# A change to a kernel

A Trainium2 kernel in raw Bass. Each change is traced through the code before it is run; then its result is given, and at the end why.

## The inputs

From the reference program:

~~~python
kernel_name = 'mk_seq_postln_d1_jaxref_r8_59e7ca'
~~~

The reference program's inputs, by name, type and shape:

~~~text
L0_attn_x: float32 [32, 256, 128]
L0_attn_W_in: float32 [512, 128]
L0_attn_conv_w: float32 [256, 1, 4]
L0_attn_conv_b: float32 [256]
L0_attn_W_x: float32 [33, 256]
L0_attn_A_log: float32 [256, 16]
L0_attn_D_param: float32 [256]
L0_attn_W_dt: float32 [256, 1]
L0_attn_b_dt: float32 [256]
L0_attn_W_out: float32 [128, 256]
L0_ffn_w1_w: float32 [512, 128]
L0_ffn_w1_s: float32 [512]
L0_ffn_w2_w: float32 [512, 128]
L0_ffn_w2_s: float32 [512]
L0_ffn_h1_w: float32 [512, 512]
L0_ffn_h1_s: float32 [512]
L0_ffn_h2_w: float32 [512, 512]
L0_ffn_h2_s: float32 [512]
L0_ffn_w3_w: float32 [128, 512]
L0_ffn_w3_s: float32 [128]
~~~

## The kernel

This version passes the check below. Parts that the changes do not touch are left out, as marked.

~~~python
from contextlib import ExitStack
import numpy as np
import concourse.bass as bass
from concourse import mybir
F32 = mybir.dt.float32
ALU = mybir.AluOpType
ACT = mybir.ActivationFunctionType
P = 128
SEQS, SEQ, DM = 32, 256, 128
DI, NS, TAPS = 256, 16, 4
NC = DI // P
HID = 512
NH = HID // P
TB = 512
NT = TB // P
PER = TB // SEQ
NB = SEQS * SEQ // TB
SN, SD = 8, 16
NG = NS // SN
GT = 4
GROUPS = NG * DI // SD // GT
TILES = GROUPS * GT
STEPS = TILES // 2
HALF = STEPS // NC
PARITIES = 2
LOADS = NC * PARITIES
SLOTS = 3
DA_RING = 8
H_PAIRS = 4
P_PAIRS = 4
AHEAD = 6
EPS = 1e-5
CW, CB, DP, WD, BD = 0, 4, 5, 6, 7
CHP = 8
def states_of(k):
    return (0, 0, 1, 1, 1, 1, 0, 0)[k]
def build(nc, xT, xtok, win, wx, chp, alog, cwrow, sel, wout, w1, w2, h1, h2, w3, scales, w3s, ident_in, out):
    with ExitStack() as ctx:
        def sb(name, shape, dt=F32):
            return ctx.enter_context(nc.sbuf_tensor(name, shape, dt))
        def ps(name, shape):
            return ctx.enter_context(nc.psum_tensor(name, shape, F32))
        def sem(name):
            return ctx.enter_context(nc.semaphore(name))
# ... lines 45 to 72 left out
        xdr = sb("xdr", [P, SLOTS, GT, TB])
# ... lines 74 to 85 left out
        yo = r2
# ... lines 87 to 90 left out
        scr_rows = nc.dram_tensor("scr_rows", [2, 2 * NS, TB], F32, kind="Internal").ap()
        scr_dt = nc.dram_tensor("scr_dt", [2, NC, PARITIES, SD, GT, TB], F32, kind="Internal").ap()
        scr_xd = nc.dram_tensor("scr_xd", [2, NC, PARITIES, SD, GT, TB], F32, kind="Internal").ap()
        U = [ps(f"U{i}", [P, TB]) for i in range(2)]
        X = ps("X", [P, TB])
        Y = [ps(f"Y{c}", [P, TB]) for c in range(NC)]
        G = [ps(f"G{i}", [P, TB]) for i in range(3)]
# ... lines 98 to 104 left out
        s_ip, s_conv, s_xs = sem("s_ip"), sem("s_conv"), sem("s_xs")
        s_z, s_zc, s_zs = sem("s_z"), sem("s_zc"), sem("s_zs")
        s_pr, s_rows, s_store = sem("s_pr"), sem("s_rows"), sem("s_store")
        s_b = [sem(f"s_b{g}") for g in range(NG)]
        s_c = [[sem(f"s_c{par}{g}") for g in range(NG)] for par in range(2)]
        s_dtb, s_pre, s_soft, s_dt, s_xd = sem("s_dtb"), sem("s_pre"), sem("s_soft"), sem("s_dt"), sem("s_xd")
# ... lines 111 to 113 left out
        s_xdr = [sem(f"s_xdr{i}") for i in range(SLOTS)]
        s_X, s_start = sem("s_X"), sem("s_start")
        s_dA, s_u, s_h, s_p, s_y = sem("s_dA"), sem("s_u"), sem("s_h"), sem("s_p"), sem("s_y")
# ... lines 117 to 119 left out
        s_ga, s_sg, s_up, s_upc, s_hid = sem("s_ga"), sem("s_sg"), sem("s_up"), sem("s_upc"), sem("s_hid")
        s_h1, s_g1, s_h2, s_g2, s_w3 = sem("s_h1"), sem("s_g1"), sem("s_h2"), sem("s_g2"), sem("s_w3")
        s_w3t, s_r2t = sem("s_w3t"), sem("s_r2t")
        s_cent1, s_cent2 = sem("s_cent1"), sem("s_cent2")
        s_r2, s_l2, s_rs2, s_yo, s_out = sem("s_r2"), sem("s_l2"), sem("s_rs2"), sem("s_yo"), sem("s_out")
        def halves(x):
            return x.rearrange("p (s t) -> p s t", s=PER)
        def flat(x):
            return x.rearrange("p a b -> p (a b)")
        def tile_of(x, t):
            return x[:, t * P:(t + 1) * P]
        G0, G1, G2, Y0, Y1 = G[0][:], G[1][:], G[2][:], Y[0][:], Y[1][:]
        BROWS0, BDT0 = U[1][:], G2
        BROWS, BDT = G1, G2
        BZ = G2
        BOUT, BX1, BW3 = Y1, Y1, G0
        BGATE = (G2, G1, Y1, G2)
        BUP = (Y1, G2, G1, G0)
        BH1 = (G0, G1, G2, G0)
        BH2 = (G1, G2, G0, G1)
        BLAST = (U[0][:], U[1][:], X[:], Y0)
        def bank_in(b, c):
            return (G0, G1)[c] if b < 2 else Y0
        def rows_of(b, t):
            return scr_rows[b % 2, :, t * P:(t + 1) * P]
        def load_of(k):
            c, i = divmod(k, GROUPS // NC)
            return c, i % PARITIES, i < PARITIES
        def group_no(b, c, e):
            return LOADS * b + PARITIES * c + e
        def slot_of(b, k):
            c, e, _ = load_of(k)
            return group_no(b, c, e) % SLOTS
        def rounds(run):
            for j in range(NB + 2):
                run(j, j < NB, j + 2 < NB, j + 1 < NB, 1 <= j <= NB, j >= 2)
        block = ctx.enter_context(nc.Block())
        @block.sync
        def _(sp):
            def load_xT(b):
                sp.dma_start(xT_sb[:], xT[:, bass.ts(b, TB)]).then_inc(s_xT, 16)
            def store_rows(b, ts):
                for t in ts:
                    sp.dma_start(rows_of(b, t), rows[t * 2 * NS:(t + 1) * 2 * NS, :]).then_inc(s_store, 16)
            def spread_C(b, gs):
                for g in gs:
                    piece = scr_rows[b % 2, NS + g * SN:NS + (g + 1) * SN, :]
                    sp.dma_start(crep[:, b % 2, g, :], piece.unsqueeze(1).to_broadcast([SN, SD, TB])).then_inc(s_c[b % 2][g], 16)
            def spread_B(b, g):
                if b > 0:
                    sp.wait_ge(s_X, 3 * b - g)
                piece = scr_rows[b % 2, g * SN:(g + 1) * SN, :]
                sp.dma_start(brep[:, g, :], piece.unsqueeze(1).to_broadcast([SN, SD, TB])).then_inc(s_b[g], 16)
            def store_steps(b, c, scr, x, s_stored):
                to = scr[b % 2, c].rearrange("e d q t -> q (e d) t")
                sp.dma_start(to, x[:, c, :]).then_inc(s_stored[c], 16)
            def spread_steps(b, c, e, scr, o, s_o):
                slot = group_no(b, c, e) % SLOTS
                piece = scr[b % 2, c, e].rearrange("d q t -> d (q t)")
                sp.dma_start(flat(o[:, slot, :, :]), piece.unsqueeze(0).to_broadcast([SN, SD, GT * TB])).then_inc(s_o[slot], 16)
            load_xT(0)
            sp.dma_start(flat(wc[:]), cwrow.to_broadcast([P, TAPS * DI])).then_inc(s_cw, 16)
# ... lines 182 to 185 left out
            sp.dma_start(wout_sb[:], wout.rearrange("(c p) m -> p c m", p=P)).then_inc(s_weights, 16)
            sp.wait_ge(s_rows, 1)
            store_rows(0, range(0, NT, 2))
            sp.wait_ge(s_store, 16 * NT)
            spread_B(0, 0)
            spread_C(0, (0,))
            sp.wait_ge(s_dt, 1)
            store_steps(0, 0, scr_dt, dts, s_dts)
            sp.wait_ge(s_xd, 1)
            store_steps(0, 0, scr_xd, xds, s_xds)
            sp.wait_ge(s_dts[0], 16)
            spread_steps(0, 0, 0, scr_dt, dtr, s_dtr)
            sp.wait_ge(s_xds[0], 16)
            spread_steps(0, 0, 0, scr_xd, xdr, s_xdr)
            spread_steps(0, 0, 1, scr_dt, dtr, s_dtr)
            spread_steps(0, 0, 1, scr_xd, xdr, s_xdr)
            spread_B(0, 1)
            spread_C(0, (1,))
            sp.wait_ge(s_z, 2)
            load_xT(1)
            sp.wait_ge(s_dt, 2)
            store_steps(0, 1, scr_dt, dts, s_dts)
            sp.wait_ge(s_xd, 2)
            store_steps(0, 1, scr_xd, xds, s_xds)
            sp.wait_ge(s_dts[1], 16)
            spread_steps(0, 1, 0, scr_dt, dtr, s_dtr)
            sp.wait_ge(s_xds[1], 16)
            spread_steps(0, 1, 0, scr_xd, xdr, s_xdr)
            sp.dma_start(w1_sb[:], w1).then_inc(s_weights, 16)
            sp.dma_start(w2_sb[:], w2).then_inc(s_weights, 16)
            sp.dma_start(h1_sb[:], h1.rearrange("(c p) m -> p c m", p=P)).then_inc(s_weights, 16)
            sp.dma_start(h2_sb[:], h2.rearrange("(c p) m -> p c m", p=P)).then_inc(s_weights, 16)
            sp.dma_start(w3_sb[:], w3.rearrange("(c p) m -> p c m", p=P)).then_inc(s_weights, 16)
            sp.dma_start(w3s_sb, w3s.to_broadcast([P, DM])).then_inc(s_weights, 16)
            def run(j, scan, intake, front, back, tail):
                I, A, F, T = j + 2, j + 1, j - 1, j - 2
                if scan and j > 0:
                    sp.wait_ge(s_u, TILES * j)
                    spread_steps(j, 1, 0, scr_xd, xdr, s_xdr)
                if front and back:
                    sp.wait_ge(s_rows, A + 1)
                    store_rows(A, range(NT))
                if scan:
                    sp.wait_ge(s_dA, TILES * j + 3 * GT)
                    spread_steps(j, 1, 1, scr_dt, dtr, s_dtr)
                    if back:
                        sp.wait_ge(s_r1, F + 1)
                    sp.dma_start(xtok_sb[:], xtok[bass.ts(j, TB), :].rearrange("(t p) m -> p t m", p=P)).then_inc(s_xtok, 16)
                if front and back:
                    sp.wait_ge(s_store, 16 * NT * (A + 1))
                    spread_C(A, (0, 1))
                    spread_B(A, 1)
                if intake:
                    sp.wait_ge(s_ip, 2 * A + 2)
                    sp.wait_ge(s_z, 2 * A + 2)
                    load_xT(I)
                if scan and not back:
                    sp.wait_ge(s_u, TILES * j + 3 * GT)
                    spread_steps(j, 1, 1, scr_xd, xdr, s_xdr)
                    sp.wait_ge(s_rows, A + 1)
                    store_rows(A, range(NT))
                    sp.wait_ge(s_store, 16 * NT * (A + 1))
                    spread_C(A, (0, 1))
                    spread_B(A, 1)
                if front:
                    sp.wait_ge(s_dt, 2 * A + 1)
                    store_steps(A, 0, scr_dt, dts, s_dts)
                    sp.wait_ge(s_xd, 2 * A + 1)
                    store_steps(A, 0, scr_xd, xds, s_xds)
                if scan and back:
                    sp.wait_ge(s_u, TILES * j + 3 * GT)
                    spread_steps(j, 1, 1, scr_xd, xdr, s_xdr)
                if front:
                    sp.wait_ge(s_dts[0], 16 * (A + 1))
                    sp.wait_ge(s_dA, TILES * j + 4 * GT)
                    spread_steps(A, 0, 0, scr_dt, dtr, s_dtr)
                    sp.wait_ge(s_dt, 2 * A + 2)
                    store_steps(A, 1, scr_dt, dts, s_dts)
                    sp.wait_ge(s_xds[0], 16 * (A + 1))
                    sp.wait_ge(s_u, TILES * j + 4 * GT)
                    spread_steps(A, 0, 0, scr_xd, xdr, s_xdr)
                    sp.wait_ge(s_xd, 2 * A + 2)
                    store_steps(A, 1, scr_xd, xds, s_xds)
                    spread_B(A, 0)
                if tail:
                    sp.wait_ge(s_yo, T + 1)
                    sp.dma_start(out[bass.ts(T, TB), :].rearrange("(t p) m -> p t m", p=P), yo[:]).then_inc(s_out, 16)
                if front:
                    sp.wait_ge(s_dA, TILES * j + 7 * GT)
                    spread_steps(A, 0, 1, scr_dt, dtr, s_dtr)
                    sp.wait_ge(s_u, TILES * j + 7 * GT)
                    spread_steps(A, 0, 1, scr_xd, xdr, s_xdr)
                    sp.wait_ge(s_dts[1], 16 * (A + 1))
                    sp.wait_ge(s_dA, TILES * A)
                    spread_steps(A, 1, 0, scr_dt, dtr, s_dtr)
                    sp.wait_ge(s_xds[1], 16 * (A + 1))
            rounds(run)
            sp.wait_ge(s_out, 16 * NB)
        @block.gpsimd
        def _(pool):
            def add_dt(b, c):
                pool.wait_ge(s_soft, 4 * b - 4 + 2 * c + 2)
                nc.gpsimd.tensor_tensor(dts[:, c, :], dts[:, c, :], soft[:, c, :], ALU.add).then_inc(s_dt, 1)
            def times_dt(b, c):
                pool.wait_ge(s_dt, 2 * b + 1 + c)
                pool.wait_ge(s_xs, 2 * b + 1 + c)
                if b > 0:
                    pool.wait_ge(s_xds[c], 16 * b)
                nc.gpsimd.tensor_tensor(xds[:, c, :], dts[:, c, :], xs[:, b % 2, c, :], ALU.mult).then_inc(s_xd, 1)
            def output_term(b, v):
                g = states_of(v // 2)
                if v in (0, HALF // 2):
                    pool.wait_ge(s_c[b % 2][g], 16 * (b // 2 + 1))
                if v >= P_PAIRS or b > 0:
                    pool.wait_ge(s_y, GROUPS * b + (v - P_PAIRS) // 2 + 1)
                pool.wait_ge(s_h, TILES * b + 2 * v + 2)
                hs, qs = 2 * (v % H_PAIRS), 2 * (v % P_PAIRS)
                nc.gpsimd.tensor_tensor(pb[:, qs:qs + 2, :], hb[:, hs:hs + 2, :],
                                        crep[:, b % 2, g:g + 1, :].to_broadcast([P, 2, TB]), ALU.mult).then_inc(s_p, 1)
            def rsqrt(mv, ve, rs, s_l, s_rs, b):
                pool.wait_ge(s_l, 2 * b + 2)
                nc.gpsimd.tensor_tensor(ve[:], mv[:, :, 1], eps[:], ALU.add).then_inc(s_rs, 1)
                pool.wait_ge(s_rs, 2 * b + 1)
                nc.gpsimd.tensor_tensor(rs[:], ve[:], mhalf[:], ALU.pow).then_inc(s_rs, 1)
            def normalise(o, r, mv, ve, rs, s_l, s_rs, s_cent, s_o, b):
                rsqrt(mv, ve, rs, s_l, s_rs, b)
                nc.gpsimd.tensor_tensor(o[:], r[:], mv[:, :, 0:1].to_broadcast([P, NT, DM]), ALU.subtract).then_inc(s_cent, 1)
                pool.wait_ge(s_rs, 2 * b + 2)
                pool.wait_ge(s_cent, b + 1)
                nc.gpsimd.tensor_tensor(o[:], o[:], rs[:].unsqueeze(2).to_broadcast([P, NT, DM]), ALU.mult).then_inc(s_o, 1)
            nc.gpsimd.memset(mhalf[:], -0.5).then_inc(s_zero, 1)
            nc.gpsimd.memset(eps[:], EPS).then_inc(s_zero, 1)
# ... lines 318 to 321 left out
                nc.gpsimd.tensor_tensor(part, part, win_sb[:, c * P:(c + 1) * P].unsqueeze(1).to_broadcast([P, TAPS, P]), ALU.mult).then_inc(s_wc1, 1)
            pool.wait_ge(s_soft0, 4)
            pool.wait_ge(s_dt, 1)
            nc.gpsimd.tensor_tensor(dts[:, 1, :], dts[:, 1, :], soft[:, 1, :], ALU.add).then_inc(s_dt, 1)
            pool.wait_ge(s_xd, 1)
            times_dt(0, 1)
            def run(j, scan, intake, front, back, tail):
                I, A, F, T = j + 2, j + 1, j - 1, j - 2
                for v in range(STEPS):
                    if v == 4 and back:
                        rF = r1[:, F % 2, :, :]
                        normalise(rF, rF, mv1, ve1, rs1, s_l1, s_rs1, s_cent1, s_x1, F)
                    if v == 10 and tail:
                        if j == NB + 1:
                            rsqrt(mv2, ve2, rs2, s_l2, s_rs2, T)
                            continue
                        normalise(yo, r2, mv2, ve2, rs2, s_l2, s_rs2, s_cent2, s_yo, T)
                    if v in (7, 8) and back:
                        for m in range(2 * (v - 7), 2 * (v - 7) + 2):
                            pool.wait_ge(s_sg, 4 * F + 1 + m)
                            pool.wait_ge(s_upc, 4 * F + 1 + m)
                            nc.gpsimd.tensor_tensor(hid[:, m, :], hid[:, m, :], up[:, m, :], ALU.mult).then_inc(s_hid, 1)
                    if v == (5 if back else 9) and front:
                        add_dt(A, 0)
                        times_dt(A, 0)
                    if v == (6 if back else 11) and front:
                        add_dt(A, 1)
                    if v == (9 if back else 12) and front:
                        times_dt(A, 1)
                    if scan:
                        output_term(j, v)
            rounds(run)
        @block.scalar
        def _(act):
            def decay(b, u):
                k, q = divmod(u, GT)
                c, e, fresh = load_of(k)
                slot = slot_of(b, k)
                if fresh and q == 0:
                    act.wait_ge(s_dtr[slot], 16 * (group_no(b, c, e) // SLOTS + 1))
                if u >= DA_RING or b > 0:
                    act.wait_ge(s_h, TILES * b + u - DA_RING + 1)
                nc.scalar.activation(halves(dA[:, u % DA_RING, :])[:, :, 1:SEQ], halves(dtr[:, slot, q, :])[:, :, 1:SEQ],
                                     ACT.Exp, scale=negA[:, u:u + 1]).then_inc(s_dA, 1)
            def fill_X(b, i):
                g = i % 2
                if i < 2:
                    act.wait_ge(s_b[g], 16 * (b + 1))
                if b > 0 or i > 0:
                    act.wait_ge(s_u, TILES * b + (0, 2 * GT, 6 * GT)[i])
                nc.scalar.activation(X[:], brep[:, g, :], ACT.Copy).then_inc(s_X, 1)
            def copy_conv(b, c):
                act.wait_ge(s_ip, 2 * b + 1 + c)
                nc.scalar.activation(conv[:, c, :], bank_in(b, c), ACT.Identity, bias=chp_sb[:, c, CB:CB + 1]).then_inc(s_conv, 1)
            def silu_conv(b, c):
                act.wait_ge(s_conv, 2 * b + 1 + c)
                nc.scalar.activation(xs[:, b % 2, c, :], conv[:, c, :], ACT.Silu).then_inc(s_xs, 1)
            def copy_z(b, c):
                act.wait_ge(s_z, 2 * b + 1 + c)
                nc.scalar.activation(zs[:, b % 2, c, :], BZ, ACT.Copy).then_inc(s_zc, 1)
            def silu_z(b):
                act.wait_ge(s_zc, 2 * b + 2)
                z = flat(zs[:, b % 2, :, :])
                nc.scalar.activation(z, z, ACT.Silu).then_inc(s_zs, 1)
            def copy_rows(b):
                act.wait_ge(s_pr, b + 1)
                if b > 0:
                    act.wait_ge(s_store, 16 * NT * b)
                nc.scalar.activation(rows[:], (BROWS if b else BROWS0)[:, 0:P], ACT.Copy).then_inc(s_rows, 1)
            def softplus(b, c):
                act.wait_ge(s_dtb, b + 1)
                act.wait_ge(s_dts[c], 16 * b)
                act.wait_ge(s_xd, 2 * b - 1 + c)
                for f, o in ((ACT.Abs, soft), (ACT.Relu, dts)):
                    nc.scalar.activation(o[:, c, :], BDT, f, bias=chp_sb[:, c, BD:BD + 1],
                                         scale=chp_sb[:, c, WD:WD + 1]).then_inc(s_pre, 1)
                act.wait_ge(s_pre, 4 * b - 4 + 2 * c + 2)
                nc.scalar.activation(soft[:, c, :], soft[:, c, :], ACT.Exp, scale=-1.0).then_inc(s_soft, 1)
                act.wait_ge(s_soft, 4 * b - 4 + 2 * c + 1)
                nc.scalar.activation(soft[:, c, :], soft[:, c, :], ACT.Ln, bias=1.0).then_inc(s_soft, 1)
            def softplus_part(c, f):
                o = soft if f == ACT.Abs else dts
                nc.scalar.activation(o[:, c, :], BDT0, f, bias=chp_sb[:, c, BD:BD + 1],
                                     scale=chp_sb[:, c, WD:WD + 1]).then_inc(s_pre0, 1)
            def softplus_rest(c):
                act.wait_ge(s_pre0, 2 * c + 2)
                nc.scalar.activation(soft[:, c, :], soft[:, c, :], ACT.Exp, scale=-1.0).then_inc(s_soft0, 1)
                act.wait_ge(s_soft0, 2 * c + 1)
                nc.scalar.activation(soft[:, c, :], soft[:, c, :], ACT.Ln, bias=1.0).then_inc(s_soft0, 1)
            def gelu(o, kind, banks, s_in, s_done, b, ms):
                for m in ms:
                    act.wait_ge(s_in, 4 * b + 1 + m)
                    nc.scalar.activation(o[:, m, :], banks[m], ACT.Gelu, scale=sc_sb[:, kind, m:m + 1]).then_inc(s_done, 1)
# ... lines 415 to 419 left out
            for c in range(NC):
                act.wait_ge(s_ip, 1 + c)
                nc.scalar.activation(xs[:, 0, c, :], bank_in(0, c), ACT.Silu, bias=chp_sb[:, c, CB:CB + 1]).then_inc(s_xs, 1)
                act.sem_inc(s_conv, 1)
            act.preload_act_table_set("natural_log_exp_and_others")
            copy_rows(0)
            act.wait_ge(s_rows, 1)
            for t in range(1, NT, 2):
                nc.scalar.dma_start(rows_of(0, t), rows[t * 2 * NS:(t + 1) * 2 * NS, :]).then_inc(s_store, 16)
            act.wait_ge(s_dtb, 1)
            softplus_part(0, ACT.Abs)
# ... lines 431 to 439 left out
            copy_z(0, 0)
            copy_z(0, 1)
            fill_X(0, 0)
            act.wait_ge(s_aneg, 1)
            act.wait_ge(s_zero, 3)
            for u in range(AHEAD):
                decay(0, u)
            def run(j, scan, intake, front, back, tail):
                I, A, F, T = j + 2, j + 1, j - 1, j - 2
                if j == 1:
                    act.wait_ge(s_weights, 16 * 8)
                for v in range(STEPS):
                    if v == 10 and scan:
                        fill_X(j, 2)
                    if v == 15 and front:
                        fill_X(A, 0)
                    for u in (2 * v + AHEAD, 2 * v + AHEAD + 1):
                        if u < TILES and scan:
                            decay(j, u)
                        if u >= TILES and front:
                            decay(A, u - TILES)
                    if v == 3 and scan:
                        fill_X(j, 1)
                    if v == 0 and j == 0:
                        copy_conv(1, 0)
                    if v == 2 and j == 0:
                        copy_conv(1, 1)
                    if v == 1 and tail:
                        gelu(g2, 3, BH2, s_h2, s_g2, T, (0, 1))
                    if v == (4 if back else 3) and front:
                        copy_z(A, 0)
                    if v == 4 and tail:
                        gelu(g2, 3, BH2, s_h2, s_g2, T, (2, 3))
                    if v == (1 if back else 4) and front:
                        silu_conv(A, 0)
                        silu_conv(A, 1)
                        act.preload_act_table_set("natural_log_exp_and_others")
                    if v == 5 and front:
                        copy_z(A, 1)
                    if v == 6:
                        if back:
                            act.wait_ge(s_x1t, F + 1)
                            nc.scalar.activation(x1T[:], BX1, ACT.Copy).then_inc(s_x1c, 1)
                        if j == 0:
                            silu_z(0)
                        if front:
                            silu_z(A)
                        for m in range(NH) if back else ():
                            act.wait_ge(s_ga, 4 * F + 1 + m)
                            nc.scalar.activation(hid[:, m, :], BGATE[m], ACT.Silu,
                                                 scale=sc_sb[:, 0, m:m + 1]).then_inc(s_sg, 1)
                            act.wait_ge(s_up, 4 * F + 1 + m)
                            nc.scalar.activation(up[:, m, :], BUP[m], ACT.Copy,
                                                 scale=sc_sb[:, 1, m:m + 1]).then_inc(s_upc, 1)
                        if front:
                            act.preload_act_table_set("natural_log_exp_and_others")
                    if v == (2 if back else 6) and front:
                        copy_rows(A)
                        softplus(A, 0)
                    if v == (3 if back else 7) and front:
                        softplus(A, 1)
                    if v == 11 and intake:
                        copy_conv(I, 0)
                    if v == 12 and back:
                        gelu(g1, 2, BH1, s_h1, s_g1, F, (0, 1))
                    if v == 14 and back:
                        gelu(g1, 2, BH1, s_h1, s_g1, F, (2, 3))
                    if v == 15 and intake:
                        copy_conv(I, 1)
            rounds(run)
        @block.vector
        def _(dve):
            def gate(b, c):
                dve.wait_ge(s_y, GROUPS * b + GROUPS // NC * (c + 1))
                dve.wait_ge(s_zs, b + 1)
                if b > 0:
                    dve.wait_ge(s_op, b)
                nc.vector.tensor_tensor(gT[:, c, :], Y[c][:], zs[:, b % 2, c, :], ALU.mult).then_inc(s_gate, 1)
            def stats(r, st, mv, s_r, s_l, b):
                dve.wait_ge(s_r, b + 1)
                for t in range(NT):
                    last = nc.vector.bn_stats(st[:, t, :], r[:, t, :])
                last.then_inc(s_l, 1)
                dve.wait_ge(s_l, 2 * b + 1)
                nc.vector.memset(taker[:], 0.0)
                for t in range(NT):
                    last = nc.vector.bn_aggr(mv[:, t, :], st[:, t, :])
                last.then_inc(s_l, 1)
# ... lines 528 to 538 left out
            def run(j, scan, intake, front, back, tail):
                I, A, F, T = j + 2, j + 1, j - 1, j - 2
                for v in range(STEPS):
                    if scan:
                        k, q = divmod(2 * v, GT)
                        c, e, fresh = load_of(k)
                        slot = slot_of(j, k)
                        if fresh and q == 0:
                            dve.wait_ge(s_xdr[slot], 16 * (group_no(j, c, e) // SLOTS + 1))
                        if v in (0, 4, 12):
                            dve.wait_ge(s_X, 3 * j + 1 + (0, 4, 12).index(v))
                        for i in range(2):
                            if v > 0 or j > 0:
                                dve.wait_ge(s_h, TILES * j + 2 * v + i - 1)
                            nc.vector.tensor_tensor(U[i][:], X[:], xdr[:, slot, q + i, :], ALU.mult).then_inc(s_u, 1)
                        if v >= H_PAIRS or j > 0:
                            dve.wait_ge(s_p, STEPS * j + v - H_PAIRS + 1)
                        for i in range(2):
                            u = 2 * v + i
                            dve.wait_ge(s_dA, TILES * j + u + 1)
                            dve.wait_ge(s_u, TILES * j + u + 1)
                            nc.vector.tensor_tensor_scan(hb[:, 2 * (v % H_PAIRS) + i, :], dA[:, u % DA_RING, :], U[i][:],
                                                         0.0, ALU.mult, ALU.add).then_inc(s_h, 1)
# ... lines 562 to 567 left out
                    if v == 3 and back:
# ... lines 569 to 572 left out
                        stats(rF, st1, mv1, s_r1, s_l1, F)
                    if v == 5 and j == NB + 1:
                        dve.wait_ge(s_out, 16 * T)
                        for t in range(NT):
                            dve.wait_ge(s_w3t, t + 1)
                            nc.vector.tensor_tensor(r2[:, t, :], BLAST[t][:, 0:P], x1[:, T % 2, t, :], ALU.add).then_inc(s_r2t, 1)
                            dve.wait_ge(s_r2t, t + 1)
                            last = nc.vector.bn_stats(st2[:, t, :], r2[:, t, :])
                        last.then_inc(s_l2, 1)
                        dve.wait_ge(s_l2, 2 * T + 1)
                        nc.vector.memset(taker[:], 0.0)
                        for t in range(NT):
                            last = nc.vector.bn_aggr(mv2[:, t, :], st2[:, t, :])
                        last.then_inc(s_l2, 1)
                        dve.wait_ge(s_rs2, 2 * T + 2)
                        nc.vector.memset(taker[:], 0.0)
                        for t in range(NT):
                            last = nc.vector.tensor_scalar(yo[:, t, :], r2[:, t, :], mv2[:, t, 0:1], rs2[:, t:t + 1],
                                                           ALU.subtract, ALU.mult)
                        last.then_inc(s_yo, 1)
                    elif v == 5 and tail:
                        dve.wait_ge(s_w3, T + 1)
                        if T > 0:
                            dve.wait_ge(s_out, 16 * T)
                        nc.vector.tensor_tensor(flat(r2[:]), BW3, flat(x1[:, T % 2, :, :]), ALU.add).then_inc(s_r2, 1)
                        stats(r2, st2, mv2, s_r2, s_l2, T)
                    if v == 9 and scan:
                        gate(j, 0)
            rounds(run)
        @block.tensor
        def _(pe):
            def in_conv(b, c):
                to = bank_in(b, c)
                for s in range(TAPS):
                    last = nc.tensor.matmul(halves(to)[:, :, s:SEQ], wc[:, TAPS - 1 - s, c * P:(c + 1) * P],
                                            halves(xT_sb[:])[:, :, 0:SEQ - s], start=(s == 0), stop=(s == TAPS - 1),
                                            skip_group_check=True)
                last.then_inc(s_ip, 1)
            def z_proj(b, c):
                nc.tensor.matmul(BZ, win_sb[:, DI + c * P:DI + (c + 1) * P], xT_sb[:], start=True, stop=True).then_inc(s_z, 1)
            def rows_proj(b):
                for c in range(NC):
                    pe.wait_ge(s_xs, 2 * b + 1 + c)
                    for t in range(NT):
                        quarter = slice(t * 2 * NS, (t + 1) * 2 * NS)
                        last = nc.tensor.matmul((BROWS if b else BROWS0)[quarter, 0:P], wx_sb[:, c, 0:2 * NS],
                                                tile_of(xs[:, b % 2, c, :], t), start=(c == 0),
                                                stop=(c == NC - 1), skip_group_check=True,
                                                tile_position=(0, t * 2 * NS))
                last.then_inc(s_pr, 1)
            def dt_proj(b):
                for c in range(NC):
                    last = nc.tensor.matmul(BDT if b else BDT0, wx_sb[:, c, 2 * NS:2 * NS + 1].to_broadcast([P, P]),
                                            xs[:, b % 2, c, :], start=(c == 0), stop=(c == NC - 1))
                last.then_inc(s_dtb, 1)
            def start_sum(b, c):
                if b > 0:
                    pe.wait_ge(s_gate, 2 * b - 1 + c)
                pe.wait_ge(s_xs, 2 * b + 1 + c)
                nc.tensor.matmul(Y[c][:], diagD[:, c, :], xs[:, b % 2, c, :], start=True, stop=False,
                                 skip_group_check=True).then_inc(s_start, 1)
            def sum_group(b, k):
                c, e, _ = load_of(k)
                pe.wait_ge(s_p, STEPS * b + 2 * k + 2)
                for q in range(GT):
                    rows32 = slice(q * 2 * SD, (q + 1) * 2 * SD)
                    last = nc.tensor.matmul(Y[c][rows32, :], sel_sb[:, e, :], pb[:, (GT * k + q) % (2 * P_PAIRS), :],
                                            start=False, stop=(k % (GROUPS // NC) == GROUPS // NC - 1),
                                            skip_group_check=True, tile_position=(0, q * 2 * SD))
                last.then_inc(s_y, 1)
            def hidden(to, w, m, x, s_x, s_done, b):
                for k in range(NH):
                    if m == 0:
                        pe.wait_ge(s_x, 4 * b + 1 + k)
                    last = nc.tensor.matmul(to, w[:, k, m * P:(m + 1) * P], x[:, k, :], start=(k == 0), stop=(k == NH - 1))
                last.then_inc(s_done, 1)
            def gate_proj(b, m):
                nc.tensor.matmul(BGATE[m], w1_sb[:, m * P:(m + 1) * P], x1T[:], start=True, stop=True).then_inc(s_ga, 1)
            def up_proj(b, m):
                nc.tensor.matmul(BUP[m], w2_sb[:, m * P:(m + 1) * P], x1T[:], start=True, stop=True).then_inc(s_up, 1)
            def down_last(b):
                pe.wait_ge(s_g2, 4 * b + 4)
                for t in range(NT):
                    for k in range(NH):
                        last = nc.tensor.matmul(BLAST[t][:, 0:P], tile_of(g2[:, k, :], t), w3_sb[:, k, :],
                                                start=(k == 0), stop=(k == NH - 1), skip_group_check=True)
                    last.then_inc(s_w3t, 1)
            def down(b):
                pe.wait_ge(s_w3s, 1)
                pe.wait_ge(s_g2, 4 * b + 4)
                for k in range(NH):
                    for t in range(NT):
                        last = nc.tensor.matmul(tile_of(BW3, t), tile_of(g2[:, k, :], t), w3_sb[:, k, :],
                                                start=(k == 0 and t == 0), stop=(k == NH - 1), skip_group_check=True)
                last.then_inc(s_w3, 1)
            def out_proj(b):
                pe.wait_ge(s_gate, 2 * b + 2)
                for t in range(NT):
                    for c in range(NC):
                        last = nc.tensor.matmul(tile_of(BOUT, t), tile_of(gT[:, c, :], t), wout_sb[:, c, :],
                                                start=(t == 0 and c == 0), stop=(c == NC - 1), skip_group_check=True)
                last.then_inc(s_op, 1)
            def turn_x1(b):
                pe.wait_ge(s_x1, b + 1)
                for t in range(NT):
                    last = nc.tensor.transpose(tile_of(BX1, t), x1[:, b % 2, t, :], ident[:])
                last.then_inc(s_x1t, 1)
# ... lines 680 to 684 left out
            pe.wait_ge(s_wx, 16)
            rows_proj(0)
            dt_proj(0)
            pe.wait_ge(s_pre0, 4)
            z_proj(0, 0)
            pe.wait_ge(s_zc, 1)
            z_proj(0, 1)
            pe.wait_ge(s_ident, 16)
            pe.wait_ge(s_diag, NC)
            pe.wait_ge(s_sel, 16)
            def run(j, scan, intake, front, back, tail):
                I, A, F, T = j + 2, j + 1, j - 1, j - 2
                if j == 1:
                    pe.wait_ge(s_weights, 16 * 8)
                for v in range(STEPS):
                    if v == 1 and back:
                        sum_group(F, GROUPS - 1)
                    if v >= 3 and v % 2 and scan:
                        sum_group(j, (v - 3) // 2)
                    if v == 0 and j == 0:
                        pe.wait_ge(s_xT, 16 * 2)
                        pe.wait_ge(s_xs, 1)
                        in_conv(1, 0)
                    if v == 1 and j == 0:
                        pe.wait_ge(s_xs, 2)
                        in_conv(1, 1)
                    if v == 0 and tail and j != NB:
                        hidden(BH2[1], h2_sb, 1, g1, s_g1, s_h2, T)
                    if v == 1 and tail and j != NB:
                        hidden(BH2[2], h2_sb, 2, g1, s_g1, s_h2, T)
                    if v == 2 and scan:
                        if j > 0 and front:
                            pe.wait_ge(s_conv, 2 * A + 2)
                        start_sum(j, 0)
                    if v == 2 and front and not back:
                        pe.wait_ge(s_zc, 2)
                        z_proj(A, 0)
                    if v == (2 if back else 5) and front:
                        if tail:
                            pe.wait_ge(s_g2, 4 * T + 1)
                        elif back:
                            pe.wait_ge(s_rows, j + 1)
                        rows_proj(A)
                        if tail:
                            pe.wait_ge(s_g2, 4 * T + 2)
                        elif back:
                            pe.wait_ge(s_pre, 4 * j)
                        else:
                            pe.wait_ge(s_zc, 2 * A + 2)
                        dt_proj(A)
                    if v == 2 and back:
                        out_proj(F)
                    if v == 3 and tail:
                        if front:
                            pe.wait_ge(s_rows, A + 1)
                        pe.wait_ge(s_g2, 4 * T + 1)
                        hidden(BH2[3], h2_sb, 3, g1, s_g1, s_h2, T)
                    if v == 3 and front and back:
                        pe.wait_ge(s_pre, 4 * A)
                        z_proj(A, 0)
                    if v == 4 and front:
                        pe.wait_ge(s_zc, 2 * A + 1)
                        z_proj(A, 1)
                    if v == 4 and tail:
                        if j == NB + 1:
                            down_last(T)
                        else:
                            down(T)
                    if v == 5 and back:
                        turn_x1(F)
                    if v == 6 and back:
                        pe.wait_ge(s_x1c, F + 1)
                        if front:
                            pe.wait_ge(s_zc, 2 * A + 2)
                        gate_proj(F, 0)
                        up_proj(F, 0)
                        if not tail:
                            pe.wait_ge(s_rows, A + 1)
                        gate_proj(F, 1)
                        pe.wait_ge(s_sg, 4 * F + 1)
                        up_proj(F, 1)
                    if v == 7 and back:
                        pe.wait_ge(s_upc, 4 * F + 1)
                        gate_proj(F, 2)
                        pe.wait_ge(s_sg, 4 * F + 2)
                        up_proj(F, 2)
                        pe.wait_ge(s_upc, 4 * F + 2)
                        gate_proj(F, 3)
                        if tail:
                            pe.wait_ge(s_r2, T + 1)
                        elif front:
                            pe.wait_ge(s_conv, 2 * A + 1)
                        up_proj(F, 3)
                    if v == 9 and back:
                        pe.wait_ge(s_upc, 4 * F + 4)
                        hidden(BH1[0], h1_sb, 0, hid, s_hid, s_h1, F)
                    if v == 10 and scan:
                        if back:
                            pe.wait_ge(s_sg, 4 * F + 3)
                        start_sum(j, 1)
                    if v == 10 and back:
                        hidden(BH1[1], h1_sb, 1, hid, s_hid, s_h1, F)
                    if v == 10 and intake:
                        pe.wait_ge(s_xT, 16 * I + 16)
                        pe.wait_ge(s_gate, 2 * j + 1)
                        in_conv(I, 0)
                    if v == 13 and intake:
                        pe.wait_ge(s_conv, 2 * I + 1)
                        in_conv(I, 1)
                    if v == 11 and back:
                        hidden(BH1[2], h1_sb, 2, hid, s_hid, s_h1, F)
                    if v == 12 and back:
                        pe.wait_ge(s_g1, 4 * F + 1)
                        hidden(BH1[3], h1_sb, 3, hid, s_hid, s_h1, F)
                    if v == 14 and back:
                        pe.wait_ge(s_g1, 4 * F + 2)
                        hidden(BH2[0], h2_sb, 0, g1, s_g1, s_h2, F)
                    if v == 15 and j == NB - 1:
                        hidden(BH2[1], h2_sb, 1, g1, s_g1, s_h2, F)
                        hidden(BH2[2], h2_sb, 2, g1, s_g1, s_h2, F)
            rounds(run)
def kernel(L0_attn_x, L0_attn_W_in, L0_attn_conv_w, L0_attn_conv_b, L0_attn_W_x, L0_attn_A_log, L0_attn_D_param,
           L0_attn_W_dt, L0_attn_b_dt, L0_attn_W_out, L0_ffn_w1_w, L0_ffn_w1_s, L0_ffn_w2_w, L0_ffn_w2_s,
# ... lines 808 to 810 left out
    def arr(a):
        return np.asarray(a)
    def chan(a, k):
        return arr(a).reshape(NC, P, k).transpose(1, 0, 2)
    x = arr(L0_attn_x).reshape(SEQS * SEQ, DM)
    chp = np.concatenate([chan(L0_attn_conv_w, TAPS), chan(L0_attn_conv_b, 1), chan(L0_attn_D_param, 1),
                          chan(L0_attn_W_dt, 1), chan(L0_attn_b_dt, 1)], axis=2)
    by_tile = arr(L0_attn_A_log).reshape(NC, GT, PARITIES, SD, NG, SN)
    alog = np.stack([by_tile[k // (GROUPS // NC), q, k % PARITIES, :, states_of(k), :].T.reshape(P)
                     for k in range(GROUPS) for q in range(GT)], axis=1)
    sel = np.zeros((SN, SD, PARITIES, PARITIES, SD), dtype=np.float32)
    for d in range(SD):
# ... lines 823 to 835 left out
    for name, a in ins.items():
        arrays[f"{name}_d"] = np.ascontiguousarray(a)
        args[name] = nc.dram_tensor(f"{name}_d", list(a.shape), mybir.dt.from_np(arrays[f"{name}_d"].dtype),
                                    kind="ExternalInput").ap()
    args["out"] = nc.dram_tensor("out_d", [SEQS * SEQ, DM], F32, kind="ExternalOutput").ap()
# ... lines 841 to 844 left out
~~~

## The check

Each version is built for the chip and then run in the instruction-level simulator with its race detector on. The run must end, and the outputs must be finite and agree with the reference within bounds. A version can fail by a data race, a semaphore race, a deadlock, NaN or inf, wrong values, a read of memory that it has not written, or a refusal by the build. The simulator fills memory that was never written with NaN and refuses most reads of bytes that still belong to an earlier tile. The race detector takes semaphore waits and drains, with what follows from them, as order. Queue order serves between TensorE's matmuls and transposes, except in the row-tile case below; on another engine it does not order a compute instruction's write after an earlier compute instruction's read, whatever the distance. It also counts as data races, when nothing orders them, two engines on one PSUM bank and 32-partition quadrant, reads included; two matmuls from different row tiles of one tiling mode into one bank and quadrant; and two Pool instructions in which different Q7 cores both read or both write the same 16 partitions, the cores being counted from each operand's start partition. A wait on an engine's compute instruction covers its earlier compute instructions. Most reads of SBUF or PSUM bytes last written under another tensor's name are refused, padding included.

## Change 1, to the kernel above

~~~diff
--- before.py
+++ after.py
@@ -222,39 +222,26 @@
                 if scan and j > 0:
                     sp.wait_ge(s_u, TILES * j)
                     spread_steps(j, 1, 0, scr_xd, xdr, s_xdr)
-                if front and back:
-                    sp.wait_ge(s_rows, A + 1)
-                    store_rows(A, range(NT))
                 if scan:
                     sp.wait_ge(s_dA, TILES * j + 3 * GT)
                     spread_steps(j, 1, 1, scr_dt, dtr, s_dtr)
                     if back:
                         sp.wait_ge(s_r1, F + 1)
                     sp.dma_start(xtok_sb[:], xtok[bass.ts(j, TB), :].rearrange("(t p) m -> p t m", p=P)).then_inc(s_xtok, 16)
-                if front and back:
-                    sp.wait_ge(s_store, 16 * NT * (A + 1))
-                    spread_C(A, (0, 1))
-                    spread_B(A, 1)
                 if intake:
                     sp.wait_ge(s_ip, 2 * A + 2)
                     sp.wait_ge(s_z, 2 * A + 2)
                     load_xT(I)
-                if scan and not back:
+                if scan:
                     sp.wait_ge(s_u, TILES * j + 3 * GT)
                     spread_steps(j, 1, 1, scr_xd, xdr, s_xdr)
+                if front:
                     sp.wait_ge(s_rows, A + 1)
                     store_rows(A, range(NT))
-                    sp.wait_ge(s_store, 16 * NT * (A + 1))
-                    spread_C(A, (0, 1))
-                    spread_B(A, 1)
-                if front:
                     sp.wait_ge(s_dt, 2 * A + 1)
                     store_steps(A, 0, scr_dt, dts, s_dts)
                     sp.wait_ge(s_xd, 2 * A + 1)
                     store_steps(A, 0, scr_xd, xds, s_xds)
-                if scan and back:
-                    sp.wait_ge(s_u, TILES * j + 3 * GT)
-                    spread_steps(j, 1, 1, scr_xd, xdr, s_xdr)
                 if front:
                     sp.wait_ge(s_dts[0], 16 * (A + 1))
                     sp.wait_ge(s_dA, TILES * j + 4 * GT)
@@ -266,15 +253,20 @@
                     spread_steps(A, 0, 0, scr_xd, xdr, s_xdr)
                     sp.wait_ge(s_xd, 2 * A + 2)
                     store_steps(A, 1, scr_xd, xds, s_xds)
+                    sp.wait_ge(s_store, 16 * NT * (A + 1))
                     spread_B(A, 0)
-                if tail:
-                    sp.wait_ge(s_yo, T + 1)
-                    sp.dma_start(out[bass.ts(T, TB), :].rearrange("(t p) m -> p t m", p=P), yo[:]).then_inc(s_out, 16)
+                    spread_C(A, (0,))
                 if front:
                     sp.wait_ge(s_dA, TILES * j + 7 * GT)
                     spread_steps(A, 0, 1, scr_dt, dtr, s_dtr)
                     sp.wait_ge(s_u, TILES * j + 7 * GT)
                     spread_steps(A, 0, 1, scr_xd, xdr, s_xdr)
+                    spread_B(A, 1)
+                    spread_C(A, (1,))
+                if tail:
+                    sp.wait_ge(s_yo, T + 1)
+                    sp.dma_start(out[bass.ts(T, TB), :].rearrange("(t p) m -> p t m", p=P), yo[:]).then_inc(s_out, 16)
+                if front:
                     sp.wait_ge(s_dts[1], 16 * (A + 1))
                     sp.wait_ge(s_dA, TILES * A)
                     spread_steps(A, 1, 0, scr_dt, dtr, s_dtr)
@@ -331,7 +323,7 @@
                     if v == 4 and back:
                         rF = r1[:, F % 2, :, :]
                         normalise(rF, rF, mv1, ve1, rs1, s_l1, s_rs1, s_cent1, s_x1, F)
-                    if v == 10 and tail:
+                    if v == 13 and tail:
                         if j == NB + 1:
                             rsqrt(mv2, ve2, rs2, s_l2, s_rs2, T)
                             continue
@@ -341,12 +333,12 @@
                             pool.wait_ge(s_sg, 4 * F + 1 + m)
                             pool.wait_ge(s_upc, 4 * F + 1 + m)
                             nc.gpsimd.tensor_tensor(hid[:, m, :], hid[:, m, :], up[:, m, :], ALU.mult).then_inc(s_hid, 1)
-                    if v == (5 if back else 9) and front:
+                    if v == 9 and front:
                         add_dt(A, 0)
                         times_dt(A, 0)
-                    if v == (6 if back else 11) and front:
+                    if v == 11 and front:
                         add_dt(A, 1)
-                    if v == (9 if back else 12) and front:
+                    if v == 12 and front:
                         times_dt(A, 1)
                     if scan:
                         output_term(j, v)
@@ -466,7 +458,7 @@
                         copy_conv(1, 1)
                     if v == 1 and tail:
                         gelu(g2, 3, BH2, s_h2, s_g2, T, (0, 1))
-                    if v == (4 if back else 3) and front:
+                    if v == 3 and front:
                         copy_z(A, 0)
                     if v == 4 and tail:
                         gelu(g2, 3, BH2, s_h2, s_g2, T, (2, 3))
@@ -493,10 +485,10 @@
                                                  scale=sc_sb[:, 1, m:m + 1]).then_inc(s_upc, 1)
                         if front:
                             act.preload_act_table_set("natural_log_exp_and_others")
-                    if v == (2 if back else 6) and front:
+                    if v == 7 and front:
                         copy_rows(A)
                         softplus(A, 0)
-                    if v == (3 if back else 7) and front:
+                    if v == 8 and front:
                         softplus(A, 1)
                     if v == 11 and intake:
                         copy_conv(I, 0)
@@ -590,7 +582,7 @@
                             last = nc.vector.tensor_scalar(yo[:, t, :], r2[:, t, :], mv2[:, t, 0:1], rs2[:, t:t + 1],
                                                            ALU.subtract, ALU.mult)
                         last.then_inc(s_yo, 1)
-                    elif v == 5 and tail:
+                    elif v == 6 and tail and j <= NB:
                         dve.wait_ge(s_w3, T + 1)
                         if T > 0:
                             dve.wait_ge(s_out, 16 * T)
@@ -716,32 +708,19 @@
                         if j > 0 and front:
                             pe.wait_ge(s_conv, 2 * A + 2)
                         start_sum(j, 0)
-                    if v == 2 and front and not back:
-                        pe.wait_ge(s_zc, 2)
-                        z_proj(A, 0)
-                    if v == (2 if back else 5) and front:
-                        if tail:
-                            pe.wait_ge(s_g2, 4 * T + 1)
-                        elif back:
-                            pe.wait_ge(s_rows, j + 1)
-                        rows_proj(A)
+                    if v == 2 and front:
                         if tail:
                             pe.wait_ge(s_g2, 4 * T + 2)
                         elif back:
                             pe.wait_ge(s_pre, 4 * j)
                         else:
-                            pe.wait_ge(s_zc, 2 * A + 2)
-                        dt_proj(A)
+                            pe.wait_ge(s_zc, 2)
+                        z_proj(A, 0)
                     if v == 2 and back:
                         out_proj(F)
                     if v == 3 and tail:
-                        if front:
-                            pe.wait_ge(s_rows, A + 1)
                         pe.wait_ge(s_g2, 4 * T + 1)
                         hidden(BH2[3], h2_sb, 3, g1, s_g1, s_h2, T)
-                    if v == 3 and front and back:
-                        pe.wait_ge(s_pre, 4 * A)
-                        z_proj(A, 0)
                     if v == 4 and front:
                         pe.wait_ge(s_zc, 2 * A + 1)
                         z_proj(A, 1)
@@ -759,7 +738,7 @@
                         gate_proj(F, 0)
                         up_proj(F, 0)
                         if not tail:
-                            pe.wait_ge(s_rows, A + 1)
+                            pe.wait_ge(s_rows, j + 1)
                         gate_proj(F, 1)
                         pe.wait_ge(s_sg, 4 * F + 1)
                         up_proj(F, 1)
@@ -775,6 +754,17 @@
                         elif front:
                             pe.wait_ge(s_conv, 2 * A + 1)
                         up_proj(F, 3)
+                    if v == 8 and front:
+                        if back:
+                            pe.wait_ge(s_upc, 4 * F + 3)
+                        else:
+                            pe.wait_ge(s_conv, 4)
+                        rows_proj(A)
+                        if back:
+                            pe.wait_ge(s_sg, 4 * F + 4)
+                        else:
+                            pe.wait_ge(s_zc, 2 * A + 2)
+                        dt_proj(A)
                     if v == 9 and back:
                         pe.wait_ge(s_upc, 4 * F + 4)
                         hidden(BH1[0], h1_sb, 0, hid, s_hid, s_h1, F)
@@ -783,6 +773,8 @@
                             pe.wait_ge(s_sg, 4 * F + 3)
                         start_sum(j, 1)
                     if v == 10 and back:
+                        if front:
+                            pe.wait_ge(s_rows, A + 1)
                         hidden(BH1[1], h1_sb, 1, hid, s_hid, s_h1, F)
                     if v == 10 and intake:
                         pe.wait_ge(s_xT, 16 * I + 16)
@@ -792,6 +784,8 @@
                         pe.wait_ge(s_conv, 2 * I + 1)
                         in_conv(I, 1)
                     if v == 11 and back:
+                        if front:
+                            pe.wait_ge(s_pre, 4 * A)
                         hidden(BH1[2], h1_sb, 2, hid, s_hid, s_h1, F)
                     if v == 12 and back:
                         pe.wait_ge(s_g1, 4 * F + 1)
~~~

### Trace

1. Hunks in order.
- SP: for front rounds, `store_rows(A, ...)` moves to after the xdr load (j,1,1). `spread_B(A, 0)`/`spread_C(A, (0,))` go after `store_steps(A, 1, scr_xd...)`, `spread_B(A, 1)`/`spread_C(A, (1,))` after the (A,0,1) loads, and the `out` store after those. Touches scr_rows, brep, crep, s_store, s_b, s_c, s_out.
- Pool: `normalise(yo, r2, ...)` at v 13 instead of 10; add_dt/times_dt(A) at v 9, 11, 12 in every front round.
- ACT: copy_z(A,0) at v 3, copy_rows and softplus(A,0) at v 7, softplus(A,1) at v 8.
- DVE: the r2 sum and stats at v 6, with `j <= NB`.
- PE: z_proj(A,0) at v 2, before out_proj(F). rows_proj and dt_proj(A) at v 8 with new waits. The wait for gate_proj(F,1) becomes `j + 1`. BH1[1] and BH1[2] get waits, and BH2[3] loses its s_rows wait.

2. G2 at PE v 2. z_proj(A,0) writes G2. In a tail round its last user is BH2[1], read by gelu m=1, and `pe.wait_ge(s_g2, 4 * T + 2)` covers that read. At j=1 the last user is dt_proj(1); s_pre gains 4 per block from block 1, so `s_pre >= 4` means both softplus calls have read it. At j=0, `s_zc >= 2` covers z of block 0. z_proj(A,1) keeps its wait 2A+1, and gate_proj(F,0) waits s_zc 2A+2.

3. Moving z_proj(A,0) ahead of out_proj(F) drops out_proj's wait `s_gate >= 2F+2` from its past. Does copy_z(A,0) then overwrite zs[A%2,0] under gate(F,0), which has the same parity? start_sum(j,0), earlier in PE v 2, waits `s_gate >= 2*j - 1` = 2F+1, so gate(F,0) is finished. copy_z(A,1) depends on z_proj(A,1) at v 4, behind out_proj's wait for 2F+2. Ordered for both halves.

4. G1. At j=0, rows_proj(1) waits s_conv 4: two from sem_inc, two from copy_conv(1,·), so conv(1,1) has left G1. In back rounds G1 carries BGATE[1], then BUP[2]; `s_upc >= 4F+3` is the copy of up m=2. The next writer is BH1[1] at v 10, after `s_rows >= A+1`. Without front there is no rows_proj.

5. gate_proj(F,1) at j=1 waits s_rows 2. rows(1) in round 0 gives exactly 2, while rows(2) now comes later in round 1. The old value 3 would have blocked on v 8; the new one does not. In tail rounds, gate_proj(F,1) follows down, which waited g2 4T+4, so BH2[3] has been read.
BH2[3] at v 3 waits g2 4T+1, and rows(A) is not in G1 yet.

6. dt_proj at v 8 writes G2 after BGATE[3], read by silu m=3: `s_sg >= 4F+4`. At j=0, s_zc 4 is both copies of z(1). BH1[2] at v 11 waits s_pre 4A; for A=2 that is 8, the full count of softplus(A,1). BH1[3] and BH2[0] keep their g1 waits.
rows_proj writes four quadrants from one row position, so there is no clash between different row tiles.

7. G0: up_proj(F,3) waits s_r2 T+1, now raised at DVE v 6. Is there a cycle? PE v 7 waits for DVE v 6, which needs s_w3 (PE v 4), s_p 16j+3 (Pool v 2), dA up to 14 (issued by ACT v 3), and s_out 16T. The last comes from the previous round's SP stream. None needs PE v 7 or later. ACT v 6 waits on up m=3, and this resolves too.

8. ACT v 7 waits s_pr from PE v 8. PE v 7 needs s_p 16j+6 (Pool v 5), and PE v 8 needs only ACT v 6. ACT v 7 decays u=20,21 before copy_rows and needs dtr(j,1,1), which SP issues after dA 12, ahead of any s_rows wait. PE v 9 then sums for gate(j,0) on DVE. ACT fill_X(j,2) at v 10 waits s_u 24, needing DVE v 11 and Pool's term 7. No loop appears.

9. Late SP chain for middle round j. s_rows (ACT v 7), s_dt 2A+1 and s_xd 2A+1 (Pool v 9) precede dtr(A,0,0), needed by ACT v 13. Then s_dt 2A+2 (Pool v 11) and s_xd 2A+2 (Pool v 12) precede spread_B(A,0), which also waits s_X 3A (ACT v 10). fill_X(A,0) needs it at ACT v 15. dtr(A,0,1) waits dA 28, issued by ACT v 10, and is needed at ACT v 15 for u=4. The out store waits s_yo from Pool v 13, which needs stats at DVE v 6 and terms up to 12. dtr(A,1,0), queued behind it, is needed only at ACT v 5 of the next round. All can finish.

10. Do the spreads read landed rows? `sp.wait_ge(s_store, 16 * NT * (A + 1))` stands before B(A,0), so all four stores have landed for B and C. The Trainium skill's DMA page requires exactly such a full completion wait. brep[1] is overwritten after s_X 3A-1, the fill_X(j,1) count. crep[A%2] was last read by term(A-2). SP has waited s_u 32j+12, behind which DVE waited s_p at least 16j, all of round j-1. scr_rows[A%2] was read by the spreads for A-2, whose completions ACT and Pool awaited before those same counts.

11. copy_rows(A) waits s_store 64A, the old rows stored. softplus waits s_dts[c] 16A and s_xd 2A-1+c, so soft, dts and the previous multiply are finished. silu_conv(A) writes xs[A%2], whose reader times_dt(j-1,1) gave s_xd 2j, awaited by softplus(j,1) in round j-1. For j=1 that is s_xd 2, before silu_conv(2). start_sum(j-1,1) precedes in_conv(A,·) on PE, which silu_conv's conv input needs.

12. yo/r2. At v 13 Pool waits s_l2 2T+2, so both statistics are finished. The next DVE write of r2, st2 and mv2 waits s_out 16T, hence normalise and store. x1[T%2] is read at DVE v 6 while Pool normalises parity F. At j=NB+1, v 5 takes the last-round branch and `j <= NB` blocks a second sum; Pool's rsqrt at v 13 answers s_rs2. At j=NB, front and scan are false and the store waits s_yo only.

13. Part of the DVE run body (gate(F,1), r1) is left out; the printed waits on s_gate and s_r1 carry what is needed. Softplus after the v 6 preload stays in the exp/ln set.

14. No fault found. The riskiest new access is copy_z(A,0) into zs after the earlier z_proj; it closes by `pe.wait_ge(s_gate, 2 * b - 1 + c)` in start_sum. Next riskiest is rows_proj in G1, closed by `s_upc >= 4F+3` and `s_rows >= A+1`. The forecast is a pass; what remains is a missed cycle in the longer SP chain.

Verdict before the run: it passes the check (chance of passing: 87 in 100).

### Result

The version passed the check. It also gave the right result on a Trainium2 chip.

## Why change 1 passed

A near version deadlocked:

~~~text
DeadlockException: Deadlock detected!
simulate(): machine quiescent with 5 timeline(s) still parked — deadlock:
  Core 0: DVE is stuck at I-8114 (EventSemaphore, just before kernel.py:597): s_w3 (Sem174) is 15 and must be >= 16. Everything found on this core that adds to it has run; PE I-10745 (Matmult, kernel.py:665) is the last in program order.
  Core 0: SP is stuck at I-10838 (EventSemaphore, just after kernel.py:272): barrier_Pool_Activation_PE_DVE_SP_release (Sem97) is 0 and must be >= 1. PL I-10841 (EventSemaphore) would add 4, but comes 1 instruction after I-10840, where PL is stuck.
[cut]
~~~

From that version to this one (the hunks that bear on the fault; 16 others are left out):

~~~diff
--- before.py
+++ after.py
@@ -591,5 +583,5 @@
                                                            ALU.subtract, ALU.mult)
                         last.then_inc(s_yo, 1)
-                    elif v == 6 and tail:
+                    elif v == 6 and tail and j <= NB:
                         dve.wait_ge(s_w3, T + 1)
                         if T > 0:
~~~

NB is 32*256/512 = 16, so round j = 17 (NB+1) has T = 15. In that round PE calls `down_last(T)`, which increments `s_w3t`. Only `down` adds to `s_w3`, for T = 0 to 14, so `s_w3` ends at 15.

In the kernel before the change the r2 sum was `elif v == 5 and tail`, chained to `if v == 5 and j == NB + 1`. Both tests used one v, so the final-round branch excluded the ordinary one.

Moving the sum to v 6 ends that exclusion. At j = 17, v = 5 takes the final branch, and v = 6 would reach the ordinary one too. The added `j <= NB` restores the exclusion.

The near version has `elif v == 6 and tail` without it. DVE runs `dve.wait_ge(s_w3, T + 1)` and needs 16; the message shows `s_w3` at 15, with everything found that adds to it already run. That matches the missing guard exactly.

The deciding rule is the code's own count; the message confirms it.

The passing version's other moved work is covered by its waits: `s_upc` 4F+3 and `s_rows` A+1 around rows in G1, `s_sg` 4F+4 and `s_pre` 4A around dt in G2, and `s_store` before the spreads.

The trace in hindsight. The forecast was right. Step 12 decided it: "`j <= NB` blocks a second sum" is the guard whose absence deadlocks the near version, though the trace did not count `s_w3` to 15 there and did not rank this place in step 14. Step 13 rested partly on left-out lines of the DVE run body. The pass settles, for the simulator, the doubt left in step 14 about a missed cycle in the longer SP chain; the separate run on the chip also gave the right result.

To carry over. When a branch of an `if`/`elif` chain is moved to another loop index, check that it still excludes the special-case branch, and in the last round count whether the semaphore it waits on still gets its increment.
